# A change to a kernel

A Trainium2 kernel in raw Bass for eight cores. Each change is traced through the code before it is run; then its result is given, and at the end why.

## The inputs

From the reference program:

~~~python
kernel_name = 'mk_sandwich_d2_jaxref_r8_2bdd86'
~~~

The reference program's inputs, by name, type and shape, before any split over the cores:

~~~text
L0_attn_x: float32 [8, 512, 128]
L0_attn_Wq: float32 [128, 128]
L0_attn_gq: float32 [128]
L0_attn_bq: float32 [128]
L0_attn_Wk: float32 [128, 128]
L0_attn_gk: float32 [128]
L0_attn_bk: float32 [128]
L0_attn_Wv: float32 [128, 128]
L0_attn_gv: float32 [128]
L0_attn_bv: float32 [128]
L0_attn_Wp: float32 [128, 128]
L0_attn_bp: float32 [128]
L0_ffn_gate_w: float32 [16, 128]
L0_ffn_w1: float32 [16, 64, 128]
L0_ffn_w2: float32 [16, 128, 64]
L0_ffn_sfc1: float32 [256, 128]
L0_ffn_sfc2: float32 [256, 128]
L0_ffn_sfc3: float32 [128, 256]
L1_attn_W_Q: float32 [128, 128]
L1_attn_W_K: float32 [128, 128]
L1_attn_W_V: float32 [128, 128]
L1_attn_W_K_prime: float32 [128, 128]
L1_attn_W_O: float32 [128, 128]
L1_attn_alpha: float32 []
L1_ffn_wqkv: float32 [2, 128, 1536]
L1_ffn_q_scale: float32 [2, 64]
L1_ffn_k_scale: float32 [2, 64]
L1_ffn_wo: float32 [2, 512, 128]
L1_ffn_ln_g: float32 [2, 128]
L1_ffn_ln_b: float32 [2, 128]
L1_ffn_w1: float32 [2, 128, 682]
L1_ffn_b1: float32 [2, 682]
L1_ffn_w2: float32 [2, 341, 128]
L1_ffn_b2: float32 [2, 128]
~~~

## The kernel

This version passes the check below. Parts that the changes do not touch are left out, as marked.

~~~python
from contextlib import ExitStack
import numpy as np
import concourse.bass as bass
from concourse import mybir
ALU = mybir.AluOpType
ACT = mybir.ActivationFunctionType
AX = mybir.AxisListType
F32 = mybir.dt.float32
F32R = mybir.dt.float32r
BF16 = mybir.dt.bfloat16
U32 = mybir.dt.uint32
P = 128
B, N, D = 8, 512, 128
T = N // P
# ... lines 15 to 19 left out
NEG = -1e30
EXPERTS, HID_E, SHARED = 16, 64, 256
UNITS = SHARED // P + EXPERTS * HID_E // P
HEADS, HD = 16, 8
G = HEADS // 4
LAYERS, LH, LD = 2, 8, 64
INNER = LH * LD
PAIRS = LH // 2
BACK = 64
# ... lines 29 to 35 stand in the diff
            return ctx.enter_context(nc.sbuf_tensor(name, shape, dt))
        def signal(name):
            return ctx.enter_context(nc.semaphore(name))
        ps = ctx.enter_context(nc.psum_tensor("ps", [P, 8, 512], F32))
        arena = ctx.enter_context(nc.sbuf_tensor("arena", [P, 8192], F32))
        arena2 = ctx.enter_context(nc.sbuf_tensor("arena2", [P, TILES * (D + 1)], F32))
        def part(start, *dims, arena=arena):
            names = "abcdef"[:len(dims)]
            size = int(np.prod(dims))
            flat = arena[:, start:start + size]
            if len(dims) == 1:
                return flat
            return flat.rearrange(f"p ({' '.join(names)}) -> p {' '.join(names)}", **dict(zip(names, dims)))
        w0 = sb("w0", [P, 4, D])
        gb_sb = sb("gb_sb", [P, 6])
        bp_sb = sb("bp_sb", [P, D])
        gate_sb = sb("gate_sb", [P, EXPERTS])
# ... lines 53 to 61 stand in the diff
        wo_sb = sb("wo_sb", [P, LAYERS, PAIRS, D])
        lngb_sb = sb("lngb_sb", [P, LAYERS, 2])
        fw1_sb = sb("fw1_sb", [P, LAYERS, 2 * HID_F])
# ... lines 65 to 67 left out
        mats = sb("mats", [P, 4, P])
        ident, shift, carry, blocks = (mats[:, i, :] for i in range(4))
        ident_bf = sb("ident_bf", [P, P], BF16)
        sel_f = part(REST * D, 8, P)[0:3 * EXPERTS]
        sel = sb("sel", [3 * EXPERTS, 8, P], BF16)
        band_f = part(3 * 4 * N, 2, P)
        band = sb("band", [P, 2, P], BF16)
        small = sb("small", [P, 81])
        half_neg = small[:, 0:16]
        ident_r = sb("ident_r", [P, P], F32R)
        calm = sb("calm", [P, N], BF16)
# ... lines 79 to 85 stand in the diff
        xn_all = part(0, TILES, D + 1, arena=arena2)
        r_st = sb("r_st", [P, REST, 6])
# ... lines 88 to 91 left out
        wcov = part(0, 3, D)
# ... lines 93 to 95 left out
        sig = part(2048, 3, N, arena=arena2)
# ... lines 97 to 102 left out
        xT = sb("xT", [P, N])
# ... lines 104 to 122 left out
        disp_T = sb("disp_T", [3 * EXPERTS, N], BF16)
        act_h = sb("act_h", [P, 2, N])
# ... lines 125 to 134 stand in the diff
        oT = sb("oT", [P, N])
        rec = sb("rec", [P, T * 4])
        o_nrm = sb("o_nrm", [P, 2, T * 4, HD])
        att = o_rows
        sq = part(0, 2, INNER)
        ssq = sb("ssq", [P, 2, LH])
        rn = sb("rn", [P, T, 2, LH])
        ra = part(1024, LH, LD)
        rb = part(1536, LH, LD)
        qk_rows = part(2048, 2, INNER)
        v_rows = part(3072, T, D)
        qT = part(0, 2, PAIRS, P, arena=arena2)
        v_mix = part(1024, T, INNER, arena=arena2)
        rq = wa_sb[:, 0:2 * INNER // P, :].rearrange("p (i a) c -> p i (a c)", i=2)
        kT = sb("kT", [P, PAIRS, (T + 1) * P])
        v_loc = part(5120, T, INNER)
        rows_of = (y, o_rows, y)
        scratch = sb("scratch", [P, 1])
# ... lines 153 to 188 left out
        s_rows = signal("s_rows")
        s_turned = signal("s_turned")
# ... lines 191 to 212 left out
        s_hid = signal("s_hid")
        s_down = signal("s_down")
# ... lines 215 to 222 stand in the diff
        s_shift = signal("s_shift")
        s_sps = signal("s_sps")
        s_exp = signal("s_exp")
# ... lines 226 to 263 left out
        out_rows = out.rearrange("(t p) d -> p t d", p=P)
        FIRST_LOADS = [(mats[:], c_mat), (w0[:], wl0)]
# ... lines 266 to 274 stand in the diff
        FIRST_LOADED = 16 * len(FIRST_LOADS)
        LOADED = {use: 16 * len(loads) for use, loads in LOADS.items()}
        block = ctx.enter_context(nc.Block())
        STEPS = 2 * G
        STEP = 8
# ... lines 280 to 294 stand in the diff
        PROBS = 2
        WEIGH = TILE
# ... lines 297 to 302 left out
        H2 = N // 2
# ... lines 304 to 321 left out
        def tiles_before(k):
            return T * (k - 1) if k <= 2 else 2 * T + 2 * (k - 3)
# ... lines 324 to 326 left out
        def _(sp):
            def store_out():
                for h in range(2):
                    half = slice(2 * h, 2 * h + 2)
                    sp.wait_ge(s_final, h + 1)
                    sp.dma_start(out_rows[:, half, :], xc[:, half, :]).then_inc(s_out, 16)
            sp.dma_start(x_in[:, :, :], x[:, 0:T, :]).then_inc(p_own, 16)
            for c in range(CHUNKS):
                r = slice(c * CHUNK, (c + 1) * CHUNK)
                sp.dma_start(x_rest[:, r, :], x[:, T + c * CHUNK:T + (c + 1) * CHUNK, :]).then_inc(p_rest[c], 16)
            for use, loads in LOADS.items():
                for dst, src in loads:
                    sp.dma_start(dst, src).then_inc(s_w[use], 16)
            for l in range(LAYERS):
                for t in range(T):
                    sp.wait_ge(l_v, l * T + t + 1)
# ... lines 343 to 348 stand in the diff
        def _(pool):
            pool.memset(calm[:, :], 0.0)
# ... lines 351 to 355 left out
            for c in range(CHUNKS):
# ... lines 357 to 360 left out
                pool.tensor_tensor(r_nm[:, r], r_mv[:, r, 0], r_rs[:, r], ALU.mult)
                pool.drain()
                pool.tensor_scalar(r_nm[:, r], r_nm[:, r], -1.0, None, ALU.mult).then_inc(p_rstd, 1)
# ... lines 364 to 368 left out
            pool.tensor_copy(sel[:, :, :], sel_f[:, :, :]).then_inc(c_moe, 1)
            for k in range(1, 3):
                pool.wait_ge(a_var, k)
                pool.tensor_tensor((ln_rs, ln_rs2)[k - 1][:, :], ln_ve[:, :], half_neg[:, 0:T], ALU.pow).then_inc(a_rstd, 1)
            pool.wait_ge(s_w["staged"], LOADED["staged"])
# ... lines 374 to 387 stand in the diff
                dst = ln_rs2 if k in (2, 4) else ln_rs
                pool.wait_ge(s_var, k)
                pool.tensor_tensor(dst[:, 0:m], ln_ve[:, 0:m], half_neg[:, 0:m], ALU.pow).then_inc(s_rstd, 1)
            pool.tensor_tensor(v_aug[:, :, :, :].rearrange("p t h c -> p (t h) c"),
                               one_at_hd.unsqueeze(1).to_broadcast([P, T * HEADS, 32]),
                               zero.unsqueeze(2).to_broadcast([P, T * HEADS, 32]), ALU.add).then_inc(s_vone, 1)
# ... lines 394 to 397 left out
            pool.tensor_copy(band[:, :, :], band_f[:, :, :])
            H = LD // 2
            for l in range(LAYERS):
                for i in range(2):
                    sc = qks_sb[:, l, i, :].unsqueeze(1).to_broadcast([P, T, LD])
                    pool.tensor_tensor(rot[:, l, 2 * i, :, :], rot_in[:, 2 * i, :, :], sc, ALU.mult)
# ... lines 404 to 415 left out
            def q_rows(l, t):
# ... lines 417 to 420 left out
                pool.tensor_tensor(qk_rows[:, 0, :], rq[:, 0, :], rq[:, 1, :], ALU.add).then_inc(l_qrow, 1)
# ... lines 422 to 445 left out
        def _(act):
            act.dma_start(small[:], c_small).then_inc(s_small, 16)
            for dst, src in FIRST_LOADS:
                act.dma_start(dst, src).then_inc(s_w0, 16)
# ... lines 450 to 452 left out
            act.copy(xT[:, :], ps[:, 0, :]).then_inc(p_cols, 1)
# ... lines 454 to 459 left out
            act.activation(cov[:, :], ps[:, 4, 0:D + 1], ACT.Copy, scale=1.0 / (B * N)).then_inc(p_cov, 1)
            act.wait_ge(p_h, 3)
            act.wait_ge(n_aff, 1)
            for i in (2, 0, 1):
                act.activation(sig[:, i, :], ps[:, 1 + i, :], ACT.Sigmoid,
                               bias=bn[:, 3, i:i + 1], scale=bn[:, 2, i:i + 1]).then_inc(s_sig, 1)
            act.wait_ge(a_turned, 1)
            act.copy(v_rows.rearrange("p t d -> p (t d)"), ps[:, 3, :]).then_inc(a_cols, 1)
            act.wait_ge(s_vvwps, 1)
            act.copy(vvw[:, :], ps[:, 4, P:2 * P]).then_inc(s_vvw, 1)
            def columns(k, dst):
                act.wait_ge(s_turned, k)
                act.copy(dst, ps[:, 0, :]).then_inc(s_cols, 1)
            act.wait_ge(a_turned, 2)
            act.copy(xT[:, :], ps[:, 0, :]).then_inc(a_cols, 1)
# ... lines 475 to 477 left out
            for n in range(UNITS):
                if n == 2:
                    act.wait_ge(s_dispps, 1)
                    act.copy(disp_T[:, :], ps[0:3 * EXPERTS, 5, :]).then_inc(s_dispT, 1)
                act.wait_ge(s_up, n + 1)
                if n >= 2:
# ... lines 484 to 495 stand in the diff
            def exps(e):
                w, jp = divmod(e, 2)
                if jp == 0 and w >= 3:
                    act.wait_ge(s_pv, 2 * (w - 2))
                for i in range(2):
                    m = 2 * e + i
# ... lines 502 to 509 stand in the diff
                .then_inc(s_vaug, 1)
            for k in range(BODIES):
                e, s, r = k - EXP_AFTER, k // STEP - 1, k % STEP
                if 0 <= e < EXPS:
# ... lines 514 to 521 stand in the diff
                        act.wait_ge(s_ops, s - 1)
                    act.copy(oT[:, :], ps[:, 6, :]).then_inc(s_oT, 1)
            columns(2, xT[:, :])
            act.wait_ge(s_zero, 1)
            act.wait_ge(s_w["local"], LOADED["local"])
            def columns_late(l, h):
                act.wait_ge(s_turned, turn_no(l, 0, h))
                act.copy(hT[0:64, H2 * h:H2 * h + H2], ps[0:64, sum_bank[h], H2:N])
                w = H2 - h
                act.copy(hT[64:P, H2 * h + 1:H2 * h + 1 + w], ps[64:P, sum_bank[h], H2:H2 + w])\
                    .then_inc(s_cols, 1)
            def normed_columns(l, h):
                act.wait_ge(s_turned, turn_no(l, 1, h))
                act.activation(xT[:, H2 * h:H2 * h + H2], ps[:, sum_bank[h], 0:H2], ACT.Identity,
                               bias=lngb_sb[:, l, 1:2], scale=lngb_sb[:, l, 0:1]).then_inc(s_cols, 1)
            def gelu(l, h, c):
# ... lines 538 to 541 left out
                act.activation(act_h[0:m, i % 2, 0:H2], ps[0:m, up_bank[h] + c % 2, 0:H2], ACT.Gelu,
                               bias=fb1_sb[0:m, l, 1, c:c + 1]).then_inc(f_act, 1)
# ... lines 544 to 550 left out
            def values(l, t):
                i = l * T + t + 1
                act.wait_ge(l_qkv, 3 * i)
                act.copy(v_loc[:, t, :], ps[:, 2, :]).then_inc(l_v, 1)
# ... lines 555 to 559 left out
            def turned_q(l, t):
                act.wait_ge(l_qps, l * T + t + 1)
                act.copy(qT[:, t % 2, :, :].rearrange("p a n -> p (a n)"), ps[:, 6, :]).then_inc(l_qT, 1)
            def turned_probs(l, t, e):
# ... lines 564 to 566 left out
                act.copy(l_pT[:, e, :, :].rearrange("p a n -> p (a n)"), ps[:, 5 + e, :]).then_inc(l_pT_in, 1)
            def exps(l, t, e):
# ... lines 569 to 571 left out
                for a in range(PAIRS):
                    h = 2 * a + e
                    last = act.activation(l_p[:, h, :], ps[:, 3 + e, a * P:(a + 1) * P], ACT.Exp,
                                          bias=l_nb[:, h:h + 1], scale=l_sc[:, t % 2, h:h + 1])
                last.then_inc(l_exp, 1)
            def heads_out(l, t):
                act.wait_ge(l_pv, l * T + t + 1)
                act.copy(l_oT[:, :, :].rearrange("p a n -> p (a n)"), ps[:, 7, :]).then_inc(l_o, 1)
# ... lines 580 to 620 left out
        def _(dve):
            H = LD // 2
            def moments(src, var):
# ... lines 624 to 629 left out
                dve.tensor_scalar(ln_ve[:, :], ln_mv[:, :, 1], EPS, None, ALU.add).then_inc(var, 1)
            def normed(src, dst, rows=None):
                for t in range(T):
                    tile = dve.tensor_scalar(dst[:, t, :], src[:, t, :], ln_mv[:, t, 0:1], ln_rs2[:, t:t + 1],
                                             ALU.subtract, ALU.mult)
                    if rows:
                        tile.then_inc(rows, 1)
                dve.drain()
            def residual_norm(k, src, x_old, shifted, x_new, dst, var, rstd, rows):
# ... lines 639 to 650 left out
                dve.tensor_tensor(ln_ve[:, :], ln_ve[:, :], x_vk[:, :], ALU.add).then_inc(var, 1)
# ... lines 652 to 669 left out
            def rest_stats(c):
# ... lines 671 to 678 left out
                dve.tensor_scalar(r_ve[:, r], r_mv[:, r, 1], EPS, None, ALU.add).then_inc(p_var, 1)
            dve.wait_ge(p_rstd, 1)
            for t in range(T):
                dve.tensor_scalar(xn_all[:, t, 0:D], x_in[:, t, :], ln_mv[:, t, 0:1], ln_rs[:, t:t + 1],
                                  ALU.subtract, ALU.mult).then_inc(p_rows, 1)
# ... lines 684 to 686 left out
            for t in range((CHUNKS - 1) * CHUNK, REST):
                dve.tensor_scalar(xn_all[:, T + t, 0:D], x_rest[:, t, :], r_rs[:, t:t + 1], r_nm[:, t:t + 1],
                                  ALU.mult, ALU.add).then_inc(p_last, 1)
# ... lines 690 to 692 left out
            dve.tensor_tensor(wcov[:, :, :], ps[:, 5, 0:3 * D].rearrange("p (i d) -> p i d", i=3), w0[:, 0:3, :],
                              ALU.mult).then_inc(p_prod, 1)
# ... lines 695 to 701 left out
            dve.tensor_scalar(bn[:, 0, :], bn[:, 0, :], 0.0, EPS, ALU.max, ALU.add).then_inc(n_var, 1)
# ... lines 703 to 707 left out
            dve.tensor_tensor(bn[:, 3, :], bn[:, 4, :], bn[:, 0, :], ALU.subtract).then_inc(n_aff, 1)
            dve.wait_ge(s_vvps, 1)
            dve.tensor_tensor(vv[:, :], ps[:, 4, 0:P], blocks, ALU.mult).then_inc(s_vv, 1)
            dve.wait_ge(s_sig, 3)
            dve.tensor_tensor(sig[:, 0, :], sig[:, 0, :], sig[:, 1, :], ALU.mult).then_inc(s_qk, 1)
# ... lines 713 to 717 left out
            def rows_ready(tiles):
                dve.drain().then_inc(s_rows, tiles)
# ... lines 720 to 725 left out
            dve.tensor_tensor(top_d[:, :], top_v[:, :, 1], top_v[:, :, 0], ALU.subtract).then_inc(s_top, 1)
# ... lines 727 to 737 left out
            for i in range(2):
                dve.tensor_tensor(disp[:, 2 + i, :, :], disp[:, i, :, :],
                                  top_w[:, i, :].unsqueeze(2).to_broadcast([P, T, EXPERTS]), ALU.mult)
            dve.drain()
            dve.tensor_tensor(disp[:, 0, :, :], disp[:, 2, :, :], disp[:, 3, :, :], ALU.add)
# ... lines 743 to 746 left out
            dve.tensor_tensor(disp[:, 1, :, :], disp[:, 0, :, :], disp_p[:, :, 0:E], ALU.subtract)
# ... lines 748 to 750 left out
            dve.tensor_tensor(disp_p[:, :, 2 * E:3 * E], disp[:, 1, :, :], disp_p[:, :, E:2 * E], ALU.subtract)\
                .then_inc(s_disp, 1)
            for n in range(UNITS):
                dve.wait_ge(s_silu, n + 1)
                if n >= 2:
                    dve.wait_ge(s_down, n - 1)
                dve.tensor_tensor(hid[:, n % 2, :], ps[:, 3 + n % 2, :], act_h[:, n % 2, :], ALU.mult)\
# ... lines 758 to 779 stand in the diff
                g, a = divmod(s, 2)
                dve.wait_ge(s_ops, s + 1)
                o = ps[:, 7, :].rearrange("p (u c) -> p u c", c=32)
                dve.reciprocal(rec[:, :], o[:, :, HD])
                dve.drain()
                dve.scalar_tensor_tensor(o_nrm[:, a, :, :], o[:, :, 0:HD], alpha_sb[:, a:a + 1],
                                         rec[:, :].unsqueeze(2).to_broadcast([P, T * 4, HD]), ALU.mult, ALU.mult)\
                    .then_inc(s_onrm, 1)
                dve.drain()
                if a == 1:
# ... lines 790 to 804 stand in the diff
            dve.wait_ge(s_lout, 1)
            residual_norm(3, ps[:, 1, :].rearrange("p (t d) -> p t d", t=T), xb, o_rows, xc, y, s_var, s_rstd, s_rows)
            def half_moments(l, h):
# ... lines 808 to 815 left out
                dve.tensor_scalar(ln_ve[:, 0:2], ln_mv[:, 0:2, 1], EPS, None, ALU.add).then_inc(s_var, 1)
            def half_normed(l, h):
                dve.wait_ge(s_rstd, half_norm_no(l, h))
                for i in range(2):
                    for dst, src in ((xn[:, 2 * h + i, 0:64], rows_of[l][:, 2 * h + i, 0:64]),
# ... lines 821 to 823 left out
                    last.then_inc(s_rows, 1)
                dve.drain()
            def hidden(l, h, c):
# ... lines 827 to 830 left out
                dve.scalar_tensor_tensor(hid[0:m, i % 2, 0:H2], ps[0:m, up_bank[h] + c % 2, H2:N],
                                         fb1_sb[0:m, l, 0, c:c + 1], act_h[0:m, i % 2, 0:H2],
                                         ALU.add, ALU.mult).then_inc(f_hid, 1)
            def ff_rows(l, h):
                src, dst = (v[:, 2 * h:2 * h + 2, :] for v in (rows_of[l], rows_of[l + 1]))
# ... lines 836 to 851 left out
            def rotated(l, t, c):
# ... lines 853 to 857 left out
                src = ps[:, c, :].rearrange("p (h d) -> p h d", d=LD)
# ... lines 859 to 866 left out
                else:
                    dve.drain()
                    dve.tensor_tensor(ra[:, :, :], ra[:, :, :], rb[:, :, :], ALU.add).then_inc(l_kread, 1)
# ... lines 870 to 880 left out
            def local_max(l, t, e):
# ... lines 882 to 886 left out
                dve.tensor_tensor(l_nb[:, r], l_mx[:, r], l_sc[:, t % 2, r], ALU.mult).then_inc(l_max, 1)
# ... lines 888 to 893 left out
            def last_moments(h):
# ... lines 895 to 900 left out
                dve.tensor_scalar(ln_ve[:, 0:2], ln_mv[:, 0:2, 1], EPS, None, ALU.add).then_inc(s_var, 1)
            def last_added(h):
# ... lines 903 to 908 left out
                dve.tensor_tensor(xc[:, half, :], xc[:, half, :], xn[:, half, :], ALU.add).then_inc(s_final, 1)
# ... lines 910 to 915 left out
            for l, n in timetable():
# ... lines 917 to 940 left out
                if n in HALF_START:
                    dve.drain()
                    half_moments(l, HALF_START.index(n))
                if n - 1 in HALF_START:
                    half_normed(l, HALF_START.index(n - 1))
# ... lines 946 to 953 left out
                if l == LAYERS - 1:
                    if n in HALF_DONE:
                        last_moments(HALF_DONE.index(n))
                    if n - 1 in HALF_DONE:
# ... lines 958 to 965 stand in the diff
                return last
            def stir(bank, times):
                for _ in range(times):
                    pe.matmul(ps[:, bank, :], calm[:, 0:P], calm[:, :], start=True, stop=True)
# ... lines 970 to 975 left out
            turn(xn_all[:, :, 0:D], ps[:, 0, :], p_rows).then_inc(p_turned, 1)
# ... lines 977 to 979 left out
            for i in range(3):
                pe.matmul(ps[:, 1 + i, :], w0[:, i, :], xT[:, :], start=True, stop=True).then_inc(p_h, 1)
# ... lines 982 to 1004 left out
            stir(0, 3)
# ... lines 1006 to 1009 left out
            stir(0, 1)
            pe.wait_ge(s_vv, 1)
            pe.matmul(ps[:, 4, P:2 * P], vv[:, :], w0[:, 3, :], start=True, stop=True).then_inc(s_vvwps, 1)
            stir(0, 1)
            pe.wait_ge(s_vvw, 1)
            pe.wait_ge(s_qk, 1)
            for t in range(T):
                last = pe.matmul(ps[:, 3, t * P:(t + 1) * P], sig[:, 0, t * P:(t + 1) * P], vvw[:, :],
# ... lines 1018 to 1024 stand in the diff
            pe.wait_ge(a_var, 2)
            stir(0, 5)
            turn(xn, ps[:, 0, :], a_rows).then_inc(a_turned, 1)
            stir(7, 2)
# ... lines 1029 to 1031 left out
            for t in range(T):
                last = pe.matmul(ps[:, 6, t * EXPERTS:(t + 1) * EXPERTS], xT[:, t * P:(t + 1) * P], gate_sb[:, :],
                                 start=True, stop=True)
            last.then_inc(s_logit, 1)
            def down(n):
                pe.wait_ge(s_hid, n + 1)
                for t in range(T):
                    last = pe.matmul(ps[:, 7, t * P:(t + 1) * P], hid[:, n % 2, t * P:(t + 1) * P], wd_sb[:, n, :],
                                     start=(n == 0 and t == 0), stop=(n == UNITS - 1), skip_group_check=True)
                last.then_inc(s_down, 1)
            for n in range(UNITS):
# ... lines 1043 to 1050 left out
                pe.matmul(ps[:, 1 + n % 2, :], wa_sb[:, n, :], xT[:, :], start=True, stop=True)
                if n < 2:
                    last = pe.matmul(ps[:, 3 + n % 2, :], wu_sb[:, n, :], xT[:, :], start=True, stop=True)
                else:
                    if n == 2:
                        pe.wait_ge(s_dispT, 1)
                    last = pe.matmul(ps[:, 3 + n % 2, :], sel[:, n - 2, :], disp_T[:, :], start=True, stop=True)
# ... lines 1058 to 1061 left out
            stir(0, 8)
            pe.wait_ge(s_var, 1)
            stir(0, 10)
# ... lines 1065 to 1092 stand in the diff
                                     start=False, stop=True, skip_group_check=True)
                last.then_inc(s_mps, 1)
            def scores_for_exps(m):
                w, j = divmod(m, 4)
                s, kt = divmod(w, 4)
# ... lines 1098 to 1100 left out
                if 3 <= m < ALL_FIVE + 3:
                    pe.wait_ge(s_exp, m - 2)
# ... lines 1103 to 1109 stand in the diff
                half = slice(h * (N // 2), (h + 1) * (N // 2))
                pe.wait_ge(s_exp, 4 * w + 4)
                if kt == 0 and h == 0 and s >= 1:
                    pe.wait_ge(s_oT, s)
                for j in range(4):
                    last = pe.matmul(ps[32 * j:32 * j + 32, 6, half], v_aug[:, kt, 4 * (s // 2) + j, :],
                                     prob[:, w % 3, j, half], start=(kt == 0 and h == 0), stop=(kt == T - 1),
                                     skip_group_check=True)
                last.then_inc(s_pv, 1)
            def turn_output(s):
                pe.wait_ge(s_oT, s + 1)
# ... lines 1121 to 1133 stand in the diff
                for i in range(2):
                    if k < EXPS:
# ... lines 1136 to 1141 stand in the diff
                    stir(5, 2)
                if 3 <= e < EXPS + 3:
                    weigh((e - 3) // 2, (e - 3) % 2)
                if r == 0 and 0 <= s < STEPS:
# ... lines 1146 to 1155 stand in the diff
                    free = (s_onrm, s)
            stir(2, 8)
            turn_rows(2, att)
# ... lines 1159 to 1165 stand in the diff
            pe.wait_ge(s_var, 3)
            stir(2, 10)
            pe.wait_ge(s_var, 4)
            stir(2, 5)
            def turn_half(l, what, h):
                k = turn_no(l, what, h)
                src = (rows_of[l], xn)[what]
                for i in range(2):
                    pe.wait_ge(s_rows, tiles_before(k) + i + 1)
                    o = H2 * (1 - what) + P * i
                    last = pe.transpose(ps[:, sum_bank[h], o:o + P], src[:, 2 * h + i, :], ident)
                last.then_inc(s_turned, 1)
# ... lines 1178 to 1183 left out
            def turn_q_or_k(l, t, c):
                i = l * T + t + 1
                rows, turned = ((l_qrow, l_qps), (l_krow, l_kps))[c]
                pe.wait_ge(rows, i)
# ... lines 1188 to 1216 left out
            def local_weigh(l, t):
# ... lines 1218 to 1221 left out
                for a in range(PAIRS):
                    for w in range(2):
                        for e in range(2):
                            h, q = 2 * a + e, slice(64 * w, 64 * w + 64)
                            last = pe.matmul(ps[64 * e:64 * e + 64, 7, a * P + 64 * w:a * P + 64 * w + 64],
                                             (v_mix, v_loc)[w][:, t, h * LD:(h + 1) * LD], l_pT[:, e, a, q],
                                             start=(a == 0 and w == 0), stop=(a == PAIRS - 1 and w == 1),
                                             skip_group_check=True)
# ... lines 1230 to 1262 left out
            def ff_down(l, h, c):
                i, m = chunk_no(l, h, c), FF[c][1]
                pe.wait_ge(f_hid, i + 1)
                for t in range(2):
                    last = pe.matmul(ps[:, sum_bank[h], t * P:(t + 1) * P], hid[0:m, i % 2, t * P:(t + 1) * P],
                                     fw2_sb[0:m, l, c, :], start=(c == 0 and t == 0), stop=(c == 2),
                                     skip_group_check=True)
# ... lines 1270 to 1326 left out
def rotary_tables():
    half = np.arange(0, LD, 2, dtype=np.float32)
    inv_freq = (np.float32(1.0) / np.float32(10000.0) ** (half / np.float32(LD))).astype(np.float32)
    t = np.arange(N, dtype=np.float32)
    freqs = (t[:, None] * inv_freq[None, :]).astype(np.float32)
    freqs = np.concatenate([freqs, freqs], axis=-1)
    base = (half + np.float32(0.4 * LD)) / np.float32(1.4 * LD)
    power = (t - N // 2) / np.float32(32.0)
    scale = base[None, :] ** power[:, None]
    scale = np.concatenate([scale, scale], axis=-1)
    sign = np.where(np.arange(LD) < LD // 2, -1.0, 1.0).astype(np.float32)
    cos, sin = np.cos(freqs), np.sin(freqs) * sign
    tables = np.stack([cos * scale, sin * scale, cos / scale, sin / scale])
    return tables.astype(np.float32).reshape(4, T, P, LD).transpose(2, 0, 1, 3)
def constants():
    mats = np.zeros((P, 4, P), np.float32)
    mats[:, 0] = np.eye(P)
    mats[:, 1] = np.eye(P, k=1)
    mats[P - 1, 2, 0] = 1.0
    mats[:, 3] = np.kron(np.eye(HEADS), np.ones((HD, HD))) * HD ** -0.5
    sel = np.zeros((3 * EXPERTS, 8, P), np.float32)
    for e in range(EXPERTS):
        sel[e::EXPERTS, e // 2, HID_E * (e % 2):HID_E * (e % 2) + HID_E] = 1.0
    q, c = np.arange(BACK)[:, None], np.arange(BACK)[None, :]
    own, back = c <= q, c >= q
    later = np.concatenate([back, own], axis=1)
    seen = np.stack([np.concatenate([np.concatenate([own, back & some], axis=1), later], axis=0)
                     for some in (True, False)], axis=1)
    band = np.where(seen, 0.0, NEG)
    small = np.zeros((P, 81), np.float32)
    small[:, 48 + HD] = 1.0
# ... lines 1358 to 1368 stand in the diff
    i = {k: np.asarray(v) for k, v in inputs.items()}
    L0, F0, L1, F1 = "L0_attn_", "L0_ffn_", "L1_attn_", "L1_ffn_"
    def cat(parts, axis=1):
        return np.concatenate(parts, axis=axis)
    def rows(v, shape):
        return np.broadcast_to(v, shape)
    fb1 = np.zeros((LAYERS, 2, 3 * P), np.float32)
    fb1[:, :, 0:HID_F] = i[F1 + "b1"].reshape(LAYERS, 2, HID_F)
    fw2 = np.zeros((LAYERS, 3 * P, D), np.float32)
    fw2[:, 0:HID_F] = i[F1 + "w2"]
    arrays = {
        "wl0": np.stack([i[L0 + w].T for w in ("Wq", "Wk", "Wv", "Wp")], axis=1),
        "gb": np.stack([i[L0 + w] for w in ("gq", "bq", "gk", "bk", "gv", "bv")], axis=1),
        "bp": rows(i[L0 + "bp"], (P, D)),
# ... lines 1383 to 1387 left out
        "wl1": np.stack([i[L1 + w].T for w in ("W_Q", "W_K", "W_K_prime", "W_V", "W_O")], axis=1),
        "alpha": rows(i[L1 + "alpha"].reshape(1, 1), (P, 1)),
        "wqkv": i[F1 + "wqkv"].reshape(LAYERS, D, 3, INNER).transpose(1, 0, 2, 3),
        "qks": rows(np.stack([i[F1 + "q_scale"], i[F1 + "k_scale"]], axis=1)[None], (P, LAYERS, 2, LD)),
        "wo": i[F1 + "wo"].reshape(LAYERS, PAIRS, P, D).transpose(2, 0, 1, 3),
        "lngb": np.stack([i[F1 + "ln_g"], i[F1 + "ln_b"]], axis=1).transpose(2, 0, 1),
        "fw1": i[F1 + "w1"].transpose(1, 0, 2),
        "fb1": fb1.reshape(LAYERS, 2, 3, P).transpose(3, 0, 1, 2),
# ... lines 1396 to 1402 stand in the diff
    cores = []
    for c in range(B):
# ... lines 1405 to 1407 left out
    args = [nc.dram_tensor(k, a.shape, mybir.dt.from_np(a.dtype), kind="ExternalInput").ap()
            for k, a in cores[0].items()]
    args.append(nc.dram_tensor("out", (N, D), F32, kind="ExternalOutput").ap())
# ... lines 1411 to 1413 left out
~~~

## The check

Each version is built for the chip and then run in the instruction-level simulator with its race detector on. The run must end, and the outputs must be finite and agree with the reference within bounds. A version can fail by a data race, a semaphore race, a deadlock, NaN or inf, wrong values, a read of memory that it has not written, or a refusal by the build. The simulator fills memory that was never written with NaN and refuses most reads of bytes that still belong to an earlier tile. The race detector takes semaphore waits and drains, with what follows from them, as order. Queue order serves between TensorE's matmuls and transposes, except in the row-tile case below; on another engine it does not order a compute instruction's write after an earlier compute instruction's read, whatever the distance. It also counts as data races, when nothing orders them, two engines on one PSUM bank and 32-partition quadrant, reads included; two matmuls from different row tiles of one tiling mode into one bank and quadrant; and two Pool instructions in which different Q7 cores both read or both write the same 16 partitions, the cores being counted from each operand's start partition. A wait on an engine's compute instruction covers its earlier compute instructions. Most reads of SBUF or PSUM bytes last written under another tensor's name are refused, padding included.

## Change 1, to the kernel above

~~~diff
--- before.py
+++ after.py
@@ -29,7 +29,7 @@
 HID_F = 341
 FF = [(0, 128), (128, 128), (256, HID_F - 256)]
 def build(nc, x, wl0, gb, bp, gate, ew_a, ew_u, ew_d, wl1, alpha, wqkv, qks, wo, lngb, fw1, fb1, fw2, fb2,
-          c_mat, c_sel, c_band, c_small, c_rot, out):
+          c_mat, c_sel, c_band, c_small, c_rot, c_place, out):
     ctx = ExitStack()
     with ctx:
         def sb(name, shape, dt=F32):
@@ -53,9 +53,9 @@
         wa_sb = sb("wa_sb", [P, UNITS, P])
         wu_sb = sb("wu_sb", [P, 2, P])
         wd_sb = sb("wd_sb", [P, UNITS, D])
-        w1_in = part(3 * 4 * N + 1408, 3, D)
-        w1_sb = sb("w1_sb", [P, 2, D])
-        waug = sb("waug", [P, 3, G, 4, 4, HD])
+        w1_sb = sb("w1_sb", [P, 5, D])
+        place_in = part(3 * 4 * N + 1408, 4, P)
+        place = sb("place", [P, 4, P], F32R)
         alpha_sb = sb("alpha_sb", [P, 2])
         wqkv_sb = sb("wqkv_sb", [P, LAYERS, 3, INNER])
         qks_sb = sb("qks_sb", [P, LAYERS, 2, LD])
@@ -79,7 +79,7 @@
         iota = small[:, 16:32]
         one_at_hd, zero = small[:, 48:80], small[:, 80:81]
         one = small[:, 17:18]
-        q_low, k_low, kp_low, k_one, kp_one = (small[:, 32 + i:33 + i] for i in range(5))
+        k_ones = small[:, 32:34]
         rot_in = part(3 * 4 * N + 384, 4, T, LD)
         rot = sb("rot", [P, LAYERS, 4, T, LD])
         x_rest = part(0, REST, D)
@@ -125,10 +125,11 @@
         hid = sb("hid", [P, 2, N])
         cov = hid[:, 1, 0:D + 1]
         vv, vvw = hid[:, 0, 0:D], hid[:, 0, D:2 * D]
-        rnd = sb("rnd", [P, 2, N], F32R)
-        q_max = sb("q_max", [P, 2, N], F32R)
+        near = sb("near", [P, 3, N], F32R)
+        left = sb("left", [P, 3, N], F32R)
+        q_max = sb("q_max", [P, G, N], F32R)
         q_exp = sb("q_exp", [P, 2, N], F32R)
-        kk = sb("kk", [P, 2, 2, N], F32R)
+        kk = sb("kk", [P, G, 2, N], F32R)
         v_aug = sb("v_aug", [P, T, HEADS, 32])
         mx = sb("mx", [P, 2, T, P], F32R)
         prob = part(0, 3, 4, N)
@@ -215,8 +216,12 @@
         s_vps = signal("s_vps")
         s_vaug = signal("s_vaug")
         s_proj = signal("s_proj")
-        s_rnd = signal("s_rnd")
-        s_part = signal("s_part")
+        s_ones = signal("s_ones")
+        s_near = signal("s_near")
+        s_placed = signal("s_placed")
+        s_first = signal("s_first")
+        s_left = signal("s_left")
+        s_spread = [[signal(f"s_spread{g}{kind}") for kind in range(3)] for g in range(G)]
         s_aps = signal("s_aps")
         s_amax = signal("s_amax")
         s_mps = signal("s_mps")
@@ -266,9 +271,9 @@
         LOADS = {
             "norm": [(gb_sb[:], gb), (bp_sb[:], bp)],
             "moe": [(gate_sb[:], gate), (sel_f, c_sel), (wa_sb[:], ew_a), (wu_sb[:], ew_u), (wd_sb[:], ew_d)],
-            "staged": [(band_f, c_band), (rot_in, c_rot), (qks_sb[:], qks), (w1_in, wl1[:, 0:3, :]),
+            "staged": [(band_f, c_band), (rot_in, c_rot), (qks_sb[:], qks), (place_in, c_place),
                        (alpha_sb[:, 0:1], alpha)],
-            "heads": [(w1_sb[:], wl1[:, 3:5, :])],
+            "heads": [(w1_sb[:], wl1)],
             "local": [(wqkv_sb[:], wqkv), (wo_sb[:], wo),
                       (lngb_sb[:], lngb), (fw1_sb[:], fw1), (fb1_sb[:], fb1), (fw2_sb[:], fw2), (fb2_sb[:], fb2)],
         }
@@ -280,15 +285,13 @@
         EXP_AFTER = STEP + 2
         EXPS = STEP * STEPS
         BODIES = EXPS + EXP_AFTER + 6
-        PROJECT_IN = {2: 2}
-        for g in range(1, G):
-            PROJECT_IN |= {16 * g - 12: 3 * g, 16 * g - 5: 3 * g + 1, 16 * g + 2: 3 * g + 2}
         ALL_FIVE = -(-2 * (EXPS - EXP_AFTER) // 3) * 3
         def exp_bank(m):
             return m % 3 if m < ALL_FIVE else (m - ALL_FIVE) % 5
         KINDS = (1, 0, 2)
-        def proj_bank(i):
-            return i if i < 2 else 7
+        TERMS = ((0, 0, 1), (0, 1, 0), (0, 1, 0))
+        KIND_BANK = (0, 1, 1)
+        SPREAD = 16 * 3
         TILE = 4
         PROJECT = -2 * TILE
         TURN = PROJECT + 5
@@ -343,6 +346,19 @@
                     sp.dma_start(v_mix[0:64, t, :], v_loc[0:64, t, :]).then_inc(l_mix[t], 16)
                     if t + 1 < T:
                         sp.dma_start(v_mix[64:P, t + 1, :], v_loc[64:P, t, :]).then_inc(l_mix[t + 1], 16)
+            def spread(g, kind):
+                dst = q_max[:, g, :] if kind == 0 else kk[:, g, kind - 1, :]
+                for r in range(3):
+                    src = (near, left)[TERMS[kind][r]]
+                    sp.dma_start(dst[r:P:4, :].bitcast(F32), src[32 * g:32 * g + 32, kind, :].bitcast(F32))\
+                        .then_inc(s_spread[g][kind], 16)
+            sp.wait_ge(s_ones, 1)
+            sp.wait_ge(s_near, 3)
+            sp.wait_ge(s_left, 3)
+            spread(0, 2)
+            for g in range(1, G):
+                for kind in KINDS:
+                    spread(g, kind)
             store_out()
             sp.wait_ge(s_out, 32)
         @block.gpsimd
@@ -374,14 +390,14 @@
             pool.wait_ge(s_disp, 1)
             pool.memset(mx[:, :, :, :].bitcast(F32), 0.0)
             pool.tensor_copy(ident_r[:, :], ident)
-            pool.memset(waug[:, :, :, :, :, :], 0.0)
+            pool.tensor_copy(place[:, :, :], place_in[:, :, :])
+            pool.memset(q_max[:, :, :].bitcast(F32), 0.0)
+            for a in range(2):
+                pool.tensor_copy(kk[:, :, a, :], k_ones[:, a:a + 1].unsqueeze(2).to_broadcast([P, G, N]))
             pool.drain()
             pool.memset(hT[64:P, 0:1], 0.0)
             pool.drain().then_inc(s_zero, 1)
-            for i in range(3):
-                for r in range(3):
-                    pool.tensor_copy(waug[:, i, :, :, r, :],
-                                     w1_in[:, i, :].rearrange("p (g j d) -> p g j d", g=G, d=HD))
+            pool.drain().then_inc(s_ones, 1)
             pool.tensor_scalar(alpha_sb[:, 1:2], alpha_sb[:, 0:1], -1.0, 1.0, ALU.mult, ALU.add)
             pool.drain().then_inc(c_heads, 1)
             def rstd(k, m=T):
@@ -484,12 +500,9 @@
                     act.wait_ge(s_hid, n - 1)
                 act.activation(act_h[:, n % 2, :], ps[:, 1 + n % 2, :], ACT.Silu).then_inc(s_silu, 1)
             columns(1, xT[:, :])
-            def rounded(i):
-                act.wait_ge(s_proj, i + 1)
-                if i >= 2:
-                    act.wait_ge(s_part, i - 1)
-                act.activation(rnd[:, i % 2, :], ps[:, proj_bank(i), :], ACT.Identity,
-                               bias=(0.0, k_one, kp_one)[KINDS[i % 3]]).then_inc(s_rnd, 1)
+            def rounded(kind):
+                act.wait_ge(s_proj, KINDS.index(kind) + 1)
+                act.copy(near[:, kind, :], ps[:, KIND_BANK[kind], :]).then_inc(s_near, 1)
             def shifts(s):
                 act.wait_ge(s_mps, s + 1)
                 act.copy(q_exp[:, s % 2, :], ps[:, 7, :]).then_inc(s_shift, 1)
@@ -502,8 +515,17 @@
                     act.wait_ge(s_sps, m + 1)
                     act.activation(prob[:, w % 3, 2 * jp + i, :], ps[:, exp_bank(m), :], ACT.Exp,
                                    scale=HD ** -0.5).then_inc(s_exp, 1)
-            for i in range(2):
-                rounded(i)
+            def placed(i):
+                act.wait_ge(s_placed, i + 1)
+                dst = (kk[:, 0, 0, :], q_max[:, 0, :])[i]
+                act.activation(dst, ps[:, (2, 6)[i], :], ACT.Identity, bias=(k_ones[:, 0:1], 0.0)[i]).then_inc(s_first, 1)
+            rounded(KINDS[0])
+            rounded(KINDS[1])
+            act.wait_ge(s_ones, 1)
+            placed(0)
+            placed(1)
+            rounded(KINDS[2])
+            act.activation(scratch[:, :], zero, ACT.Exp)
             act.wait_ge(s_vone, 1)
             act.wait_ge(s_vps, 1)
             act.copy(v_aug[:, :, :, 0:HD], ps[:, 7, :].rearrange("p (t h d) -> p t h d", t=T, d=HD))\
@@ -514,8 +536,6 @@
                     exps(e)
                 if r == 0 and 0 <= s < STEPS:
                     shifts(s)
-                if k in PROJECT_IN:
-                    rounded(PROJECT_IN[k])
                 if r == 4 and s >= 1:
                     act.wait_ge(s_pv, 8 * s)
                     if s >= 2:
@@ -758,22 +778,16 @@
                     .then_inc(s_hid, 1)
             dve.wait_ge(s_down, UNITS)
             residual_norm(1, ps[:, 7, :].rearrange("p (t d) -> p t d", t=T), xa, o_rows, xb, xn, s_var, s_rstd, s_rows)
-            def parts(i):
-                g, kind = i // 3, KINDS[i % 3]
-                dve.wait_ge(s_rnd, i + 1)
-                if kind == 0 and g >= 2:
-                    dve.wait_ge(s_mps, 2 * (g - 1))
-                if kind and g >= 2:
-                    dve.wait_ge(s_exp, 2 * STEP * (2 * (g - 2) + kind))
-                dst = q_max[:, g % 2, :] if kind == 0 else kk[:, g % 2, kind - 1, :]
-                dve.scalar_tensor_tensor(dst, rnd[:, i % 2, :], (q_low, k_low, kp_low)[kind],
-                                         ps[:, proj_bank(i), :], ALU.mult, ALU.add).then_inc(s_part, 1)
+            def remainder(kind):
+                dve.wait_ge(s_near, KINDS.index(kind) + 1)
+                dve.tensor_tensor(left[:, kind, :], ps[:, KIND_BANK[kind], :], near[:, kind, :].bitcast(F32), ALU.subtract)\
+                    .then_inc(s_left, 1)
             def maxima(n):
                 s, qt, j = n // 16, n // 4 % 4, n % 4
                 if s >= 2 and n % 16 == 0:
                     dve.wait_ge(s_mps, s - 1)
                 dve.wait_ge(s_aps, n + 1)
-                c = 32 * j + 24 + s % 2
+                c = 32 * j + 3 + 4 * (s % 2)
                 dve.tensor_reduce(mx[:, s % 2, qt, c:c + 1], ps[:, 3 + n % 3, :], AX.X, ALU.max,
                                   negate=True).then_inc(s_amax, 1)
             def output(s):
@@ -790,15 +804,15 @@
                     first, second = (o_nrm[:, i, :, :].rearrange("p (t j) d -> p t (j d)", t=T) for i in range(2))
                     dve.tensor_tensor(att[:, :, 32 * g:32 * g + 32], first, second, ALU.add)
             dve.wait_ge(c_heads, 1)
-            for i in range(2):
-                parts(i)
+            remainder(KINDS[0])
+            remainder(KINDS[1])
             for k in range(BODIES):
                 s, r = k // STEP - 1, k % STEP
+                if k == 1:
+                    remainder(KINDS[2])
                 if k < EXPS:
                     maxima(2 * k)
                     maxima(2 * k + 1)
-                if k - 1 in PROJECT_IN:
-                    parts(PROJECT_IN[k - 1])
                 if r == 7 and s >= 1:
                     output(s - 1)
             rows_ready(T)
@@ -958,8 +972,10 @@
                         last_added(HALF_DONE.index(n - 1))
         @block.tensor
         def _(pe):
-            def turn(src, dst, rows=None, count=0):
+            def turn(src, dst, rows=None, count=0, idle=None):
                 for t in range(T):
+                    if idle is not None:
+                        stir(idle, 1)
                     if rows:
                         pe.wait_ge(rows, count + (t + 1))
                     last = pe.transpose(dst[:, t * P:(t + 1) * P], src[:, t, :], ident)
@@ -1018,7 +1034,7 @@
                                  start=True, stop=True)
             last.then_inc(s_oput, 1)
             def turn_rows(k, src):
-                turn(src, ps[:, 0, :], s_rows, tiles_before(k)).then_inc(s_turned, 1)
+                turn(src, ps[:, 0, :], s_rows, tiles_before(k), idle=5).then_inc(s_turned, 1)
             stir(0, 10)
             pe.wait_ge(a_var, 1)
             stir(0, 10)
@@ -1065,28 +1081,31 @@
             pe.wait_ge(s_var, 2)
             stir(0, 5)
             turn_rows(1, xn)
-            stir(5, 2)
+            stir(5, 3)
             pe.wait_ge(s_cols, 1)
             pe.wait_ge(c_heads, 1)
             pe.wait_ge(s_w["heads"], LOADED["heads"])
-            def project_heads(i):
-                g, kind = i // 3, KINDS[i % 3]
-                pe.matmul(ps[:, proj_bank(i), :], waug[:, kind, g, :, :, :].rearrange("p j r d -> p (j r d)"),
-                          xT[:, :], start=True, stop=True).then_inc(s_proj, 1)
+            def project_heads(kind):
+                pe.matmul(ps[:, KIND_BANK[kind], :], w1_sb[:, kind, :], xT[:, :], start=True, stop=True).then_inc(s_proj, 1)
             def scores_for_maxima(n):
                 s, qt, j = n // 16, n // 4 % 4, n % 4
                 g, a = divmod(s, 2)
                 r = slice(32 * j, 32 * j + 32)
                 if n % 16 == 0:
-                    pe.wait_ge(s_part, 3 * g + 2 + a)
+                    if g == 0:
+                        pe.wait_ge(s_first, 2)
+                    else:
+                        pe.wait_ge(s_spread[g][0], SPREAD)
+                    if g or a:
+                        pe.wait_ge(s_spread[g][1 + a], SPREAD)
                 if n >= 3:
                     pe.wait_ge(s_amax, n - 2)
-                pe.matmul(ps[:, 3 + n % 3, :], q_max[r, g % 2, qt * P:(qt + 1) * P], kk[r, g % 2, a, :],
+                pe.matmul(ps[:, 3 + n % 3, :], q_max[r, g, qt * P:(qt + 1) * P], kk[r, g, a, :],
                           start=True, stop=True).then_inc(s_aps, 1)
             def turn_maxima(s):
                 g, a = divmod(s, 2)
                 stir(7, 2)
-                pe.matmul(ps[:, 7, :], ident_r[:, :], q_max[:, g % 2, :], start=True, stop=False, skip_group_check=True)
+                pe.matmul(ps[:, 7, :], ident_r[:, :], q_max[:, g, :], start=True, stop=False, skip_group_check=True)
                 pe.wait_ge(s_amax, 16 * (s + 1))
                 for qt in range(T):
                     last = pe.matmul(ps[:, 7, qt * P:(qt + 1) * P], mx[:, a, qt, :], ident_r[:, :],
@@ -1103,7 +1122,7 @@
                 elif m >= ALL_FIVE + 5:
                     pe.wait_ge(s_exp, m - 4)
                 r = slice(32 * j, 32 * j + 32)
-                pe.matmul(ps[:, exp_bank(m), :], kk[r, g % 2, a, kt * P:(kt + 1) * P], q_exp[r, a, :],
+                pe.matmul(ps[:, exp_bank(m), :], kk[r, g, a, kt * P:(kt + 1) * P], q_exp[r, a, :],
                           start=True, stop=True).then_inc(s_sps, 1)
             def weigh(w, h):
                 s, kt = divmod(w, 4)
@@ -1121,13 +1140,25 @@
                 for t in range(T):
                     last = pe.transpose(ps[:, 7, t * P:(t + 1) * P], oT[:, t * P:(t + 1) * P], ident)
                 last.then_inc(s_ops, 1)
-            for i in range(2):
-                project_heads(i)
-            for t in range(T):
-                last = pe.matmul(ps[:, 7, t * P:(t + 1) * P], xT[:, t * P:(t + 1) * P], w1_sb[:, 0, :],
-                                 start=True, stop=True)
-            last.then_inc(s_vps, 1)
+            def project_values():
+                for t in range(T):
+                    last = pe.matmul(ps[:, 7, t * P:(t + 1) * P], xT[:, t * P:(t + 1) * P], w1_sb[:, 3, :],
+                                     start=True, stop=True)
+                last.then_inc(s_vps, 1)
+            def place_first(i):
+                kind, bank = KINDS[i], (2, 6)[i]
+                pe.wait_ge(s_near, i + 1)
+                pe.matmul(ps[:, bank, :], place[:, 2 * i, :], near[:, kind, :], start=True, stop=False)
+                pe.wait_ge(s_left, i + 1)
+                pe.matmul(ps[:, bank, :], place[:, 2 * i + 1, :], left[:, kind, :], start=False, stop=True)\
+                    .then_inc(s_placed, 1)
+            project_heads(KINDS[0])
+            project_heads(KINDS[1])
+            stir(6, 1)
+            place_first(0)
             stir(6, 2)
+            place_first(1)
+            stir(7, 3)
             free = (s_vaug, 1)
             for k in range(BODIES):
                 e, s, r = k - EXP_AFTER, k // STEP - 1, k % STEP
@@ -1136,6 +1167,10 @@
                         scores_for_maxima(2 * k + i)
                     if 0 <= e < EXPS:
                         scores_for_exps(2 * e + i)
+                if k == 0:
+                    project_heads(KINDS[2])
+                if k == 1:
+                    project_values()
                 if e < 3:
                     stir(6, 3)
                 if k > EXPS and e < EXPS:
@@ -1146,10 +1181,6 @@
                     pe.wait_ge(*free)
                     turn_maxima(s)
                     free = (s_shift, s + 1)
-                if k in PROJECT_IN:
-                    pe.wait_ge(*free)
-                    project_heads(PROJECT_IN[k])
-                    free = (s_part, PROJECT_IN[k] + 1)
                 if r == 7 and s >= 1:
                     pe.wait_ge(*free)
                     turn_output(s - 1)
@@ -1159,7 +1190,7 @@
             stir(2, 2)
             pe.wait_ge(s_cols, 2)
             for t in range(T):
-                last = pe.matmul(ps[:, 1, t * P:(t + 1) * P], xT[:, t * P:(t + 1) * P], w1_sb[:, 1, :],
+                last = pe.matmul(ps[:, 1, t * P:(t + 1) * P], xT[:, t * P:(t + 1) * P], w1_sb[:, 4, :],
                                  start=True, stop=True)
             last.then_inc(s_lout, 1)
             stir(2, 6)
@@ -1358,11 +1389,15 @@
     small[:, 0:16] = -0.5
     small[:, 16:32] = np.arange(16)
     r = np.arange(P) % 32
-    small[:, 32] = np.where((r >= 16) & (r < 24), -1.0, 0.0)
     for i in range(2):
-        small[:, 33 + i] = np.where((r >= 8) & (r < 16), -1.0, 0.0) + (r == 24 + i)
-        small[:, 35 + i] = r == 24 + i
-    return [mats, sel, band.astype(np.float32), small, rotary_tables()]
+        small[:, 32 + i] = r == 3 + 4 * i
+    place = np.zeros((P, 4, P), np.float32)
+    for j in range(4):
+        for d in range(HD):
+            for i, terms in enumerate(((0, 1, 0), (0, 0, 1))):
+                for r in range(3):
+                    place[HD * j + d, 2 * i + terms[r], 32 * j + 4 * d + r] = 1.0
+    return [mats, sel, band.astype(np.float32), small, rotary_tables(), place]
 def kernel(**inputs):
     import concourse.bacc as bacc
     from concourse.bass_utils import run_bass_kernel_spmd
@@ -1396,7 +1431,7 @@
         "fw2": fw2.reshape(LAYERS, 3, P, D).transpose(2, 0, 1, 3),
         "fb2": rows(i[F1 + "b2"][None], (P, LAYERS, D)),
     }
-    for name, a in zip(("c_mat", "c_sel", "c_band", "c_small", "c_rot"), constants()):
+    for name, a in zip(("c_mat", "c_sel", "c_band", "c_small", "c_rot", "c_place"), constants()):
         arrays[name] = a
     arrays = {k: np.ascontiguousarray(a) for k, a in arrays.items()}
     tiles = i[L0 + "x"].reshape(B, T, P, D)
~~~

### Trace

1. Hunks in order.
- `build` gains `c_place`; `w1_in` and `waug` go.
- `w1_sb` grows to 5 matrices. `place_in` sits in the arena at 7552..8064, and `place` is F32R.
- `k_ones` is `small[:, 32:34]`.
- `rnd` goes; `near` and `left` come. `q_max` and `kk` get G=4 buffers.
- `s_rnd` and `s_part` go. `s_ones`, `s_near`, `s_placed`, `s_first`, `s_left` and `s_spread[g][kind]` come.
- LOADS: "staged" takes `place_in`; "heads" takes all of `wl1`.
- `PROJECT_IN` and `proj_bank` go; `TERMS`, `KIND_BANK` and `SPREAD = 48` come.
- SP gains `spread` DMAs. Pool fills `place`, `q_max` and `kk`.
- ACT: `rounded` rewritten, `placed` added. DVE: `remainder` replaces `parts`, and the maxima column moves.
- PE: `turn` gets `idle`; `project_heads`, `place_first` and `project_values` change, as do the waits of `scores_for_maxima`.
- Host: constants and the `c_place` array.

2. Row layout. `place[HD*j+d, 2*i+terms[r], 32*j+4*d+r]` maps source row 8j+d to row 32j+4d+r. `spread` writes `dst[r:P:4, :]` from rows 32g..32g+31: source 8j+d goes to r+4(8j+d) = 32j+4d+r. The two agree. The q terms (near, near, left) against the k terms (near, left, near) give near·near + near·left + left·near. `place_first(0)` is kind 1 with terms (0,1,0); `place_first(1)` is kind 0 with (0,0,1). The maxima column 32j+3+4a meets the one in `k_ones` at r == 3+4a. The values are consistent.

3. Do the arena and the operands hold? `place_in` ends at 7552+512 = 8064, below 8192; `rot_in` ends at 6528+1024 = 7552. The SBUF change is +1536 −6144 +2048 −4096 +6144 +6144 +4096 +8192 = +17920 bytes per partition. The total cannot be formed, as many allocations are left out. The spread DMAs bitcast both sides to F32, so no cast is asked of the SP queue; the Trainium skill's DMA page says a float32r destination always casts and that casting needs the GpSimd queue. Partition step 4 lies in dim 0, the dim from which the DGE takes partitions. No refusal shows in printed lines.

4. Are banks 0 and 1 shared safely? Kind 1 goes to bank 1, kind 0 to bank 0, kind 2 to bank 1. ACT copies `near` and increments `s_near`; DVE's `remainder` waits on it before reading the same bank. PE's third projection, at k=0, overwrites bank 1 after `place_first(0)` waited `s_near` 1 and `s_left` 1. So both readers are finished.

Exp scores first use banks 0 and 1 at k=10. By then PE has waited `s_amax` ≥ 18 for n=20, and DVE's third `remainder` precedes `maxima(2)`. Those waits cover it.

5. Banks 2, 6 and 7. `place_first` writes 2 and 6 and ACT reads them in `placed`. The loop's `stir(6, 3)` at k=0 comes after `scores_for_maxima(0)`, which waits `s_first` 2, so ACT has finished with bank 6. `project_values` writes bank 7 at k=1; `turn_maxima(0)` at k=8 waits `s_vaug` 1 through `free`. `weigh` starts at k=13, later still.

6. The early handshake. Pool increments `s_ones` by a drain after filling `kk` and `q_max`; ACT waits on it before `placed`, which orders the overwrites. PE at n=0 waits `s_first` 2; ACT reaches it after `s_placed` 1 and 2, which need `s_near` 2 and `s_left` 2. DVE supplies both remainders before its loop. At k=0 PE issues projection 3; ACT's `rounded(KINDS[2])` and DVE's remainder at k=1 follow. PE at n=3 needs only `s_amax` 1. Steps k=0 to 7 can run.

7. Step k=8, n=16: s=1, g=0, a=1. PE runs `pe.wait_ge(s_first, 2)`, which is met, then `if g or a: pe.wait_ge(s_spread[g][1 + a], SPREAD)`: `s_spread[0][2]` ≥ 48. Who raises it? Only SP's `spread(0, 2)`, by three DMAs of 16. Where does that stand in SP's stream? The added lines follow `sp.dma_start(v_mix[64:P, t + 1, :], ...)` at the indentation of the `for l in range(LAYERS)` statement, so they come after the whole loop and just before `store_out()`.

8. What does SP meet before the spreads? Input loads, then the weight loads, none with a printed wait, then l=0, t=0: `sp.wait_ge(l_v, 1)`. The last trip asks `l_v` ≥ 8. SP cannot pass to a later instruction while this wait is unmet; the overview page of the Trainium skill gives each engine its own instruction stream and program counter, and the DMA page says semaphore waits happen on the issuing sequencer before dispatch.

9. Can `l_v` reach 1 earlier? Its printed increment is `act.copy(v_loc[:, t, :], ps[:, 2, :]).then_inc(l_v, 1)` in `values`, which follows `act.wait_ge(l_qkv, 3 * i)`. `values` is defined after ACT's `BODIES` loop and after `columns(2, xT[:, :])`; its call is left out but cannot precede the definition.

In that loop ACT runs `shifts(1)` at k=16, which needs `s_mps` 2 from PE's `turn_maxima(1)`. PE stands at k=8 on `s_spread[0][2]`. So ACT never leaves the loop, `l_v` stays 0, SP never issues `spread(0, 2)`, and PE never goes on. The cycle is PE → SP → ACT → PE, and no timing changes it.

10. Remaining places. `turn` with `idle=5` stirs bank 5: at k=1 its dispatch reader is finished through `s_dispT`, and for the last turn `s_amax` 128 was waited in `turn_maxima(7)`. `w1_sb[:, 3]` and `[:, 4]` are W_V and W_O in the order of `wl1`, right for their two uses. The `s_mps` and `s_exp` waits of the removed `parts` guarded buffer reuse, which four buffers no longer need.

11. Weighing. The layout, bank sharing and early handshake close. The spread block queued behind the `l_v` waits closes a cycle on every schedule, met at n=16 before any output is stored. An SBUF overflow at the build is a small residual, since the total is not visible. The forecast is a deadlock.

Verdict before the run: it deadlocks (chance of passing: 3 in 100).

### Result

The version deadlocked.

~~~text
DeadlockException: Deadlock detected!
simulate(): machine quiescent with 36 timeline(s) still parked — deadlock:
  core 0 I-1353: parked on SemWait { wait: SyncWait { sync_type: semaphore, id: 180, ant_name: Some("s_aps"), wait_mode: sem_ge_imm, wait_value: Some(17), wait_reg: None }, receive_overhead_ns: 7 }
  core 0 I-215: parked on SemWait { wait: SyncWait { sync_type: semaphore, id: 132, ant_name: Some("s_var"), wait_mode: sem_ge_imm, wait_value: Some(3), wait_reg: None }, receive_overhead_ns: 35 }
[cut]
~~~

## Trying a fix

Steps 7 to 9 of the trace found this fault. The parked wait for `s_aps` 17 is DVE's in `maxima(16)`; the wait for `s_var` 3 is Pool's `rstd` wait, further downstream. The message is cut before PE's wait. A repair can issue the spreads ahead of SP's `l_v` waits.

~~~diff
--- before.py
+++ after.py
@@ -341,10 +341,4 @@
                 for dst, src in loads:
                     sp.dma_start(dst, src).then_inc(s_w[use], 16)
-            for l in range(LAYERS):
-                for t in range(T):
-                    sp.wait_ge(l_v, l * T + t + 1)
-                    sp.dma_start(v_mix[0:64, t, :], v_loc[0:64, t, :]).then_inc(l_mix[t], 16)
-                    if t + 1 < T:
-                        sp.dma_start(v_mix[64:P, t + 1, :], v_loc[64:P, t, :]).then_inc(l_mix[t + 1], 16)
             def spread(g, kind):
                 dst = q_max[:, g, :] if kind == 0 else kk[:, g, kind - 1, :]
@@ -360,4 +354,10 @@
                 for kind in KINDS:
                     spread(g, kind)
+            for l in range(LAYERS):
+                for t in range(T):
+                    sp.wait_ge(l_v, l * T + t + 1)
+                    sp.dma_start(v_mix[0:64, t, :], v_loc[0:64, t, :]).then_inc(l_mix[t], 16)
+                    if t + 1 < T:
+                        sp.dma_start(v_mix[64:P, t + 1, :], v_loc[64:P, t, :]).then_inc(l_mix[t + 1], 16)
             store_out()
             sp.wait_ge(s_out, 32)
~~~

SP now waits only for `s_ones` 1, `s_near` 3 and `s_left` 3. Pool, ACT and DVE raise them without any spread, the last by k=1, so `s_spread[0][2]` can reach 48 before n=16. The `l_v` waits come later, when ACT is free to leave its loop. Counts and space are unchanged. The remaining risk is a race or wrong value after n=16 that the deadlock hid; the printed lines show none. Chance of passing: 88 in 100.

The patched version passed the check.

The run confirms that sending the spreads before the `l_v` loop removes the deadlock, and that no race or wrong value stood behind it in the simulator; the patched version was not run on a chip. The patch cures the fault and keeps the whole change. It adds no wait. The `v_mix` DMAs now queue behind the spreads, whose waits are met by k=1, so no needed overlap is given up. The printed lines show no other place to mend.

## Why change 1 failed

A queue blocked at a wait issues nothing behind it. The rule comes from the code's order and from the Trainium skill's overview, which gives each engine its own instruction stream. Before the change the loop was safe where it stood, since no engine needed a later SP DMA to bring it to its end.

A chip would hang too (not run): the skill's hang page names unsatisfiable semaphore waits.

The trace in hindsight. The forecast was right, and by the real cause. Steps 7 to 9 decided it.

Step 9 names a later wait than the one that binds in "ACT runs `shifts(1)` at k=16, which needs `s_mps` 2". The loop does hold that wait, but ACT never gets there: it blocks at k=8 in `shifts(0)`, on `s_mps` 1, because PE's stalled n=16 precedes `turn_maxima(0)` in the same body. The cycle stands.

Step 9 leaned on an unseen call of `values`, but its definition after the loop bounds it. Step 3 left the SBUF total open; its +17920 bytes recount correctly, and the simulation having started settles that the build accepted the space. The patched version keeps the layout and bank sharing of steps 2 to 5, and its pass settles those for the simulator only.

To carry over. When a change adds DMAs to a queue that already holds waits, list every wait ahead of them and check that none depends, through other engines, on what the new DMAs must deliver.
